# Edge phase: paired transposes and row-split first edge layer, with degree normalisation done once per two batches

A Trainium2 kernel in raw Bass, reviewed for correctness before it was run.

## The reference

~~~python
import numpy as np
import jax
import jax.numpy as jnp
def _softmax(x, axis=-1):
    return jax.nn.softmax(x, axis=axis)
def _gelu(x):
    return jax.nn.gelu(x, approximate=True)
def _silu(x):
    return jax.nn.silu(x)
def _sigmoid(x):
    return jax.nn.sigmoid(x)
def _layernorm(x, axis=-1, eps=1e-05):
    m = jnp.mean(x, axis=axis, keepdims=True)
    v = jnp.var(x, axis=axis, keepdims=True)
    return (x - m) / jnp.sqrt(v + eps)
def _scatter_add(tgt, idx, src, axis=0):
    return tgt.at[idx].add(src)
def _segment_sum(src, seg, n):
    return jax.ops.segment_sum(src, seg, n)
kernel_name = 'mk_gnn_resnorm_d1_gnn_r64_a62aba'
def setup_inputs(seed: int=0):
    np.random.seed(seed)
    _w = jnp.asarray
    def _rec_inputs():
        import jax
        import jax.numpy as jnp
        _gk = jax.random.key(seed)
        x = -0.0003713 + 1 * jax.random.normal(jax.random.fold_in(_gk, 1), (100000, 128), jnp.float32)
        src = jax.random.randint(jax.random.fold_in(_gk, 2), (50000,), 0, 100000, jnp.int32)
        dst = jnp.minimum((100000 * jax.random.uniform(jax.random.fold_in(_gk, 3), (50000,)) ** 2.0).astype(jnp.int32), 99999)
        _o = jnp.argsort(dst, stable=True)
        src = src[_o]
        dst = dst[_o]
        edge_attr_64 = 0.000155561 + 1.00019 * jax.random.normal(jax.random.fold_in(_gk, 11), (50000, 64), jnp.float32)
        return (x, src, dst, edge_attr_64)
    x, src, dst, edge_attr_64 = _rec_inputs()
    def _L0_gnn_setup():
        import jax, jax.numpy as jnp
        import numpy as np
        N, E, D, ED = (100000, 9375, 128, 64)
        RMS_EPS = 1.1920929e-07
        DEG_POWER = 0.5
        key = jax.random.key(seed)
        ks = jax.random.split(key, 12)
        s = 0.05
        return {'x': jax.random.normal(ks[0], (N, D), jnp.float32), 'edge_index': jax.random.randint(ks[1], (2, E), 0, N, jnp.int32), 'edge_attr': jax.random.normal(ks[2], (E, ED), jnp.float32), 'W1n': jax.random.normal(ks[3], (D, D), jnp.float32) * s, 'b1n': jnp.zeros((D,), jnp.float32), 'W2n': jax.random.normal(ks[4], (D, D), jnp.float32) * s, 'b2n': jnp.zeros((D,), jnp.float32), 'W1e': jax.random.normal(ks[5], (ED, D), jnp.float32) * s, 'b1e': jnp.zeros((D,), jnp.float32), 'W2e': jax.random.normal(ks[6], (D, D), jnp.float32) * s, 'b2e': jnp.zeros((D,), jnp.float32), 'gin_eps': jnp.float32(0.0), 'rms_w': jnp.ones((D,), jnp.float32)}
    _L0_gnn_all = _L0_gnn_setup()
    _L0_gnn_in = {k: v for k, v in _L0_gnn_all.items() if k in ('W1n', 'b1n', 'W2n', 'b2n', 'W1e', 'b1e', 'W2e', 'b2e', 'gin_eps', 'rms_w')}
    del _L0_gnn_all
    return {'x': x, 'src': src, 'dst': dst, 'edge_attr_64': edge_attr_64, 'L0_gnn_W1n': _L0_gnn_in['W1n'], 'L0_gnn_b1n': _L0_gnn_in['b1n'], 'L0_gnn_W2n': _L0_gnn_in['W2n'], 'L0_gnn_b2n': _L0_gnn_in['b2n'], 'L0_gnn_W1e': _L0_gnn_in['W1e'], 'L0_gnn_b1e': _L0_gnn_in['b1e'], 'L0_gnn_W2e': _L0_gnn_in['W2e'], 'L0_gnn_b2e': _L0_gnn_in['b2e'], 'L0_gnn_gin_eps': _L0_gnn_in['gin_eps'], 'L0_gnn_rms_w': _L0_gnn_in['rms_w']}
def reference(x, src, dst, edge_attr_64, L0_gnn_W1n, L0_gnn_b1n, L0_gnn_W2n, L0_gnn_b2n, L0_gnn_W1e, L0_gnn_b1e, L0_gnn_W2e, L0_gnn_b2e, L0_gnn_gin_eps, L0_gnn_rms_w):
    import jax
    import jax.numpy as jnp
    def _L0_gnn_ref(x, edge_index, edge_attr, W1n, b1n, W2n, b2n, W1e, b1e, W2e, b2e, gin_eps, rms_w):
        import jax, jax.numpy as jnp
        import numpy as np
        N, E, D, ED = (100000, 9375, 128, 64)
        RMS_EPS = 1.1920929e-07
        DEG_POWER = 0.5
        src, dst = (edge_index[0], edge_index[1])
        n = x.shape[0]
        deg = jnp.maximum(jnp.zeros((n,), x.dtype).at[dst].add(1.0), 1.0)
        edge_weight = (deg[src] * deg[dst]) ** (-DEG_POWER)
        edge_msg = jax.nn.relu(edge_attr @ W1e + b1e) @ W2e + b2e
        messages = (x[src] + edge_msg) * edge_weight[:, None]
        agg = jax.ops.segment_sum(messages, dst, num_segments=n)
        combined = (1.0 + gin_eps) * x + agg
        h = jax.nn.relu(combined @ W1n + b1n) @ W2n + b2n
        out = h + x
        out = out * jax.lax.rsqrt(jnp.mean(out * out, axis=-1, keepdims=True) + RMS_EPS) * rms_w
        return out
    edge_index = jnp.stack([src, dst])
    x = _layernorm(x + _L0_gnn_ref(x, edge_index, edge_attr_64, L0_gnn_W1n, L0_gnn_b1n, L0_gnn_W2n, L0_gnn_b2n, L0_gnn_W1e, L0_gnn_b1e, L0_gnn_W2e, L0_gnn_b2e, L0_gnn_gin_eps, L0_gnn_rms_w), axis=-1)
    return x
_drawn_inputs = setup_inputs
def setup_inputs(seed=0):
    import zlib
    import numpy as np
    out = dict(_drawn_inputs(seed))
    spreads = {'L0_gnn_b1n': (0.0, 0.413),
     'L0_gnn_b2n': (0.0, 0.1),
     'L0_gnn_b1e': (0.0, 2.0),
     'L0_gnn_b2e': (0.0, 2.0),
     'L0_gnn_rms_w': (1.0, 0.2)}
    factors = {'edge_attr_64': 6.833, 'L0_gnn_W1e': 6.826, 'L0_gnn_W2e': 5.415}
    for name, (base, spread) in spreads.items():
        noise = np.random.default_rng([zlib.crc32(name.encode()), seed]).standard_normal(out[name].shape)
        drawn = base * np.exp(spread * noise) if base else spread * noise
        out[name] = jnp.asarray(drawn.astype(out[name].dtype))
    for name, factor in factors.items():
        out[name] = (out[name] * factor).astype(out[name].dtype)
    return out
~~~

## The kernel before

This version passed the check below.

Parts that the change does not touch are left out, as marked.

~~~python
import concourse.bass as bass
from concourse import mybir
from contextlib import ExitStack
class Count:
    def __init__(self, i, per, base, first=1, last=2):
        self.i, self.per, self.base, self.first, self.last = i, per, base, first, last
    def __add__(self, k):
        return Count(self.i, self.per, self.base + k, self.first, self.last)
    def __sub__(self, k):
        return Count(self.i, self.per, self.base - k, self.first, self.last)
    def __mul__(self, k):
        return Count(self.i, self.per * k, self.base * k, self.first, self.last)
    def __floordiv__(self, k):
        assert self.per % k == 0
        return Count(self.i, self.per // k, self.base // k, self.first, self.last)
    def below(self, limit):
        lo, hi = self.per * self.first + self.base, self.per * (self.last - 1) + self.base
        assert hi < limit or lo >= limit
        return hi < limit
    def value(self):
        return self.i * self.per + self.base if self.base >= 0 else self.i * self.per - -self.base
def build(nc, x, src, dst, edge_attr, W1n, b1n, W2n, b2n, W1e, b1e, W2e, b2e, gin_eps, rms_w, out):
    f32 = mybir.dt.float32
    bf16 = mybir.dt.bfloat16
    f16 = mybir.dt.float16
    i32 = mybir.dt.int32
    ALU = mybir.AluOpType
    ACT = mybir.ActivationFunctionType
    P = 128
    N, D = x.shape
    E, ED = edge_attr.shape
    RMS_EPS = 1.1920929e-07
    EPS_FLOOR = 1e-12
    LN_EPS = 1e-05
    TB = 4
    W = TB * P
    G = 7
    T = -(-E // (P * G * 2 * TB)) * G * 2 * TB
    TG = T // G
    SEG = P * TG
    BATCHES = T // TB
    GB = TG // TB
    PAIRS = BATCHES // 2
    REST = E - (G - 1) * SEG
    FULL_P, LAST_T = REST // TG, REST % TG
    assert 0 < FULL_P < P and 0 < LAST_T and TG % TB == 0 and BATCHES % 2 == 0
    NO_NODE = 2 * N
    XS = 34
    ER = 4
    SUMP = 4
    SPILL_LAG = 7
    CHUNK = 14
    STAGES = 3
    CHUNKS = T // CHUNK
    assert TG % CHUNK == 0 and T % CHUNK == 0
    DR = 4
    JOIN_STEP = 5
    JOIN_AT = 8
    ROWS = FULL_P // 32 * 32
    SKIP = 1000000.0
    BIG = 65536.0
    LOW = 2 * P
    HIGH = -(-N // LOW)
    HIGH += HIGH % 2
    CS = 4
    LISTS_AT, TURN_AT, JOINS_AT, OPS = 3, 36, 42, 2
    CHUNK_BITS = 2
    KCH = 1 << CHUNK_BITS
    KEYS = KCH * P
    HIGHS = -(-N // KEYS)
    DIGIT = 2048
    CANDS = -(-E // DIGIT)
    COLS = HIGHS + CANDS
    assert COLS <= W // 2 and 2 * HIGH <= HIGHS * KCH and HIGH <= W and DIGIT * CANDS < 65504
    assert E < 65504 and (N + P) * 2 < 2 ** 24
    NPP = N // P
    NREM = N - NPP * P
    BN = 16
    SPB = BN // TB
    BROWS = BN * P
    BLOCKS = -(-N // BROWS)
    LASTC = (N - (BLOCKS - 1) * BROWS) // P
    assert 0 < LASTC < BN and NREM
    STEPS = SPB * BLOCKS
    XR, AR = 4, 4
    RR, ZR = 4, 16
    OUT_LAG = 6
    OR = 4
    SPLIT = BLOCKS - 4
    ALONE = 128
    assert ALONE % (SPB * XR) == 0 and ALONE <= SPLIT * SPB
    agg_d = nc.dram_tensor("agg_scratch", (N + P, D), f32)
    agg_rows = agg_d[:, :]
    key_d = nc.dram_tensor("src_key_scratch", (T * P,), f16)
    spill_d = nc.dram_tensor("sums_scratch", (P, T, D), f32)
    with ExitStack() as ctx:
        def sb(name, shape, dt=f32):
            return ctx.enter_context(nc.sbuf_tensor(name, shape, dt))
        def sem(name):
            return ctx.enter_context(nc.semaphore(name))
        def sems(name, n):
            return [sem(f"{name}{i}") for i in range(n)]
        ident = sb("ident", [P, P])
        iota_i = sb("iota_i", [P, HIGH], i32)
        iota_h = sb("iota_h", [P, HIGH], f16)
        key_i = sb("key_i", [P, KCH], i32)
        key_no = sb("key_no", [P, KCH])
        iota_x = sb("iota_x", [P, COLS], f16)
        ones_b = sb("ones_b", [P, P], bf16)
        w1e = sb("w1e", [ED, D])
        w2e = sb("w2e", [D, D])
        w1n = sb("w1n", [D, D])
        w2n = sb("w2n", [D, D])
        b1e_c = sb("b1e_c", [D, 1])
        b1n_c = sb("b1n_c", [D, 1])
        rms_b = sb("rms_b", [P, D])
        eps1 = sb("eps1", [P, 1])
        eps_abs = sb("eps_abs", [P, 1])
        eps_sign = sb("eps_sign", [P, 1])
        eps_inv = sb("eps_inv", [P, 1])
        rms_eps = sb("rms_eps", [P, 1])
        ln_eps = sb("ln_eps", [P, 1])
# ... lines 123 to 131 left out
        def sb(name, shape, dt=f32):
            return counting.enter_context(nc.sbuf_tensor(name, shape, dt))
# ... lines 134 to 139 left out
        def sb(name, shape, dt=f32):
            return listing.enter_context(nc.sbuf_tensor(name, shape, dt))
# ... lines 142 to 144 left out
        def sb(name, shape, dt=f32):
            return ctx.enter_context(nc.sbuf_tensor(name, shape, dt))
        staged = sb("staged", [P, STAGES, CHUNK, D])
        persistent, early = ctx, ctx.enter_context(ExitStack())
        def sb(name, shape, dt=f32):
            return early.enter_context(nc.sbuf_tensor(name, shape, dt))
# ... lines 151 to 158 left out
        dst_f = sb("dst_f", [P, G, TG + 2])
        high_b = sb("high_b", [BATCHES, W], f16)
        low_m = sb("low_m", [P, P])
        up_m = sb("up_m", [P, P])
# ... lines 163 to 165 left out
        flags = sb("flags", [P, 2, G])
        fin_f = sb("fin_f", [P, G])
        block_i = sb("block_i", [1, BLOCKS], i32)
        block_f = sb("block_f", [1, BLOCKS])
        thr_f = sb("thr_f", [1, BLOCKS])
        tops_i = sb("tops_i", [1, G - 1], i32)
        tops_f = sb("tops_f", [1, G - 1])
        src_x = sb("src_x", [P, T], i32)
        src_top = sb("src_top", [P, T])
        cont = sb("cont", [P, T])
        length = sb("length", [P, T])
        deg = sb("deg", [P, DR, TB])
        root = sb("root", [P, 2, TB])
        ds = sb("ds", [P, 2, TB])
        digits = sb("digits", [P, KCH, COLS], f16)
        ea = sb("ea", [P, ER, 2 * TB, ED])
        highq = sb("highq", [P, ER, 2 * W], f16)
        stepping = early.enter_context(ExitStack())
        def sb(name, shape, dt=f32):
            return stepping.enter_context(nc.sbuf_tensor(name, shape, dt))
        steps = sb("steps", [P, CS, TB, LOW], f16)
        stepping.close()
        def sb(name, shape, dt=f32):
            return early.enter_context(nc.sbuf_tensor(name, shape, dt))
        picks = sb("picks", [P, 2, KCH, W], f16)
        summing = early.enter_context(ExitStack())
        def sb(name, shape, dt=f32):
            return summing.enter_context(nc.sbuf_tensor(name, shape, dt))
        oh_hi = sb("oh_hi", [P, CS, TB, HIGH], f16)
        cnt = sb("cnt", [P, 2, HIGH])
        cnt_i = sb("cnt_i", [P, 2, HIGH], i32)
# ... lines 197 to 202 left out
        cand_i = sb("cand_i", [P, CANDS], i32)
        cand_part_i = sb("cand_part_i", [P, 2, CANDS], i32)
        cand_key = sb("cand_key", [P, CANDS])
        cand_new = sb("cand_new", [P, CANDS])
        cand_own = sb("cand_own", [P, CANDS])
        cand_len = sb("cand_len", [P, CANDS])
        cand_len_i = sb("cand_len_i", [P, CANDS], i32)
        cand_low_i = sb("cand_low_i", [P, CANDS], i32)
        summing.close()
        def sb(name, shape, dt=f32):
            return early.enter_context(nc.sbuf_tensor(name, shape, dt))
        sums = sb("sums", [P, SUMP, 2 * TB, D])
        picked = sb("picked", [P, TB, COLS], f16)
        weights = sb("weights", [P, 2, TB, D])
        eaT = sb("eaT", [ED, 2, W])
        he = sb("he", [P, 2, W])
        msg = sb("msg", [P, 2, TB, D])
        early.close()
        def sb(name, shape, dt=f32):
            return persistent.enter_context(nc.sbuf_tensor(name, shape, dt))
        xn = sb("xn", [P, XR, BN, D])
        on = sb("on", [P, OR, BN, D])
        res = sb("res", [P, RR, TB, D])
        ag = sb("ag", [P, AR, BN, D])
        z = sb("z", [P, ZR, TB, D])
        cT = sb("cT", [P, 2, W])
        hn = sb("hn", [P, 2, W])
# ... lines 230 to 244 left out
        ps = [ctx.enter_context(nc.psum_tensor(f"bank{i}", [P, 512], f32)) for i in range(8)]
# ... lines 246 to 281 left out
        lists_ready = sem("lists_ready")
        ea_in = sems("ea_in", ER)
        xs_in = sems("xs_in", XS)
        highq_in = sems("highq_in", ER)
        picks_ready = sem("picks_ready")
        first_counted = sem("first_counted")
        second_counted = sem("second_counted")
        first_picked = sem("first_picked")
        deg_picked = sem("deg_picked")
        deg_floored = sem("deg_floored")
        deg_ready = sem("deg_ready")
        root_ready = sem("root_ready")
        ds_ready = sem("ds_ready")
        eaT_done = sem("eaT_done")
        eaT_ready = sem("eaT_ready")
        h_done = sem("h_done")
        h_ready = sem("h_ready")
        m_done = sem("m_done")
        msg_ready = sem("msg_ready")
        weighed = sem("weighed")
        summed = sem("summed")
        spilled = sems("spilled", 2)
# ... lines 304 to 386 left out
                return min(STEPS + 4 - lag + 2 * (i - STEPS - 4), i - near)
            return [(m, m) for m in range(reached(n), min(reached(n + 1), STEPS))]
        def block_loads(B, ring):
            return (B // ring + 1 + (isinstance(B, int) and B == BLOCKS - 1)) * 16
        def ag_landed(B, slot):
            return block_loads(B, AR) - 16 * (slot == 0)
        def place(n, u):
            return n // SPB, (u // SPB) % XR, (u // SPB) % AR, (u % SPB) * TB
        ZERO_FIRST, ZERO_THEN = 8, 20
        ZERO_AHEAD = len(agg_zeroed)
        ZERO_TILES = -(-NPP // BN)
        ZERO_DMAS = ZERO_TILES + 2
        WEIGHTS = 8
        COUNTS = ((0, 1), (6, 7))
        def count_bank(b, j):
            return ps[COUNTS[b % 2][j // 2]][:, j % 2 * (W // 2):j % 2 * (W // 2) + COLS]
        DST_DMAS = G + 2
        ROW_BANKS = ((2, 3), (4, 5), (6, 7))
        def pair_rows(q):
            return max(0, min(2 * TB, LAST_T - q * 2 * TB)) if q * 2 < GB else 0
        def ea_dmas(q):
            return 1 if q * 2 >= GB else 3 if pair_rows(q) else 2
        def ea_loaded(b):
            q = b // 2
            return 16 * sum(ea_dmas(k) for k in range(q % ER, q + 1, ER))
        ag_zero = agg_d[0:NPP * P, :].rearrange("(p i) d -> p i d", p=P)
        def block_rows(t, B):
# ... lines 414 to 421 left out
        def _(sp):
# ... lines 423 to 426 left out
            sp.wait_ge(src_padded, 1)
            src_rows(ROWS, FULL_P, 0, TG, src_first)
            src_rows(FULL_P, FULL_P + 1, 0, LAST_T, src_first)
            for s in range(1, G):
                src_rows(0, P, s, TG, src_rest)
            sp.wait_ge(zero_set, 1)
            def zero(first, last):
                for k in range(first, min(last, ZERO_TILES)):
                    c, w = k * BN, min(BN, NPP - k * BN)
                    need(sp, agg_zeroed[k % ZERO_AHEAD], 16 * (k // ZERO_AHEAD))
                    sp.dma_start(ag_zero[:, c:c + w, :], zeros[:, 0:w, :]).then_inc(agg_zeroed[k % ZERO_AHEAD], 16)
            zero(0, 2)
            for o, i in ((w1e[:, :], W1e), (w2e[:, :], W2e), (w1n[:, :], W1n), (w2n[:, :], W2n),
                         (b1e_c[:, :], b1e.rearrange("(p o) -> p o", o=1)),
                         (b1n_c[:, :], b1n.rearrange("(p o) -> p o", o=1)),
                         (rms_b[:, :], rms_w.rearrange("(o d) -> o d", o=1).partition_broadcast(P)),
                         (eps1[:, :], gin_eps.rearrange("(o d) -> o d", o=1).partition_broadcast(P))):
                sp.dma_start(o, i).then_inc(wts_in, 16)
            sp.dma_start(tops_i[:, :], bass.AP(dst.tensor, SEG - 1, [[SEG, 1], [SEG, G - 1]]),
                         allow_slow_non_contiguous=True).then_inc(tops_in, 16)
            sp.dma_start(cand_i[:, :], bass.AP(dst.tensor, 0, [[0, P], [DIGIT, CANDS]]),
                         allow_slow_non_contiguous=True).then_inc(cand_in, 16)
            for k, b2 in ((0, b2e), (1, b2n)):
                sp.dma_start(bias_r[:, k, :], b2.rearrange("(o d) -> o d", o=1).partition_broadcast(3)).then_inc(bias_in, 16)
            zero(2, ZERO_FIRST)
# ... lines 452 to 454 left out
            def row_loads(q):
                need(sp, picks_ready, (q - ER + 1) * 2)
                sp.dma_start(highq[:, q % ER, :],
                             key_d[q * 2 * W:(q + 1) * 2 * W].rearrange("(o c) -> o c", o=1).partition_broadcast(P)
                             ).then_inc(highq_in[q % ER], 16)
            def edge_loads(q):
                s, first, v = q * 2 // GB, q * 2 * TB % TG, pair_rows(q)
                def rows(lo, hi, n):
                    sp.dma_start(ea[lo:hi, q % ER, 0:n, :].rearrange("p t d -> p (t d)"),
                                 bass.AP(edge_attr.tensor, ((G - 1 - s) * SEG + lo * TG + first) * ED,
                                         [[TG * ED, hi - lo], [1, n * ED]])).then_inc(ea_in[q % ER], 16)
                need(sp, eaT_done, (q - ER + 1) * 2)
                if s > 0:
                    rows(0, P, 2 * TB)
# ... lines 469 to 478 left out
            sp.wait_ge(ea_padded, 1)
            for q in range(ER):
                row_loads(q)
                edge_loads(q)
            zero(ZERO_THEN, ZERO_TILES)
            sp.dma_start(agg_d[NPP * P:N, :], zeros[0:NREM, 0, :]).then_inc(agg_zeroed[ZERO_TILES % ZERO_AHEAD], 16)
            sp.dma_start(agg_d[N:N + P, :], zeros[:, 0, :]).then_inc(agg_zeroed[(ZERO_TILES + 1) % ZERO_AHEAD], 16)
            for q in range(ER, PAIRS):
                edge_loads(q)
                row_loads(q)
# ... lines 489 to 535 left out
        def _(pool):
# ... lines 537 to 555 left out
            COUNT_LEAD = 16
# ... lines 557 to 590 left out
            def join(s):
# ... lines 592 to 598 left out
                pool.indirect_dma_start(out=agg_rows, out_offset=bass.IndirectOffsetOnAxis(ap=fin_i[:, s:s + 1], axis=0),
                                        in_=joined[:, s, :], in_offset=None, bounds_check=N + P - 1,
                                        oob_is_err=True, compute_op=ALU.add).then_inc(group_done, 16)
            def scatter_on(t):
                if t >= TG and t % TG == JOIN_AT:
# ... lines 604 to 651 left out
        def _(act):
# ... lines 653 to 663 left out
            act.wait_ge(consts, 4)
            act.activation(iota_h[:, :], iota_i[:, :], ACT.Copy).then_inc(iota_set, 1)
            act.wait_ge(src_parts, 1)
            act.activation(src_key[:, :], src_key_i[:, :], ACT.Copy).then_inc(src_cols, 1)
            act.activation(src_top[:, :], src_top_i[:, :], ACT.Copy).then_inc(src_cols, 1)
            act.wait_ge(high_turned, 1)
            act.activation(high_b[:, :], ps[2][0:BATCHES, :], ACT.Copy).then_inc(high_ready, 1)
            act.wait_ge(dst_in, DST_DMAS * 16)
            act.activation(dst_f[:, :, :], dst_x[:, :, :], ACT.Copy).then_inc(dst_set, 1)
            act.wait_ge(dst_cols, 1)
            act.wait_ge(iota_set, 1)
            def count_step(b, u):
                s = u % CS
                need(act, counted, b - CS + 1)
                for j in range(TB - 1):
                    act.activation(steps[:, s, j, :], iota_h[:, 0:LOW], ACT.Sign,
                                   bias=dst_step[:, bass.ds(at(b * TB + j), 1)]).then_inc(steps_ready, 1)
            run(act, BATCHES, CS, count_step)
            def take_inputs(b, u):
                act.wait_ge(eaT_done, at(b + 1))
                need(act, h_done, b - 1)
                act.activation(eaT[:, u % 2, :], ps[2][0:ED, :], ACT.Copy).then_inc(eaT_ready, 1)
            def edge_step(b):
                m, r = b - 3, (b - 3) % 2
                if 0 <= m < BATCHES:
                    act.wait_ge(root_ready, m + 1)
                    need(act, weighed, m - 1)
                    act.activation(ds[:, r, :], root[:, r, :], ACT.Copy, scale=eps_inv[:, 0:1]).then_inc(ds_ready, 1)
                if b < BATCHES:
                    act.wait_ge(h_done, b + 1)
                    need(act, m_done, b - 1)
                    act.activation(he[:, b % 2, :], ps[3][:, :], ACT.Relu, bias=b1e_c[:, 0:1]).then_inc(h_ready, 1)
                if 0 <= m < BATCHES:
                    act.wait_ge(msg_ready, m + 1)
                    act.wait_ge(ds_ready, m + 1)
                    need(act, summed, (m - 1) * TB)
                    for j in range(TB):
                        last = act.activation(weights[:, r, j, :], msg[:, r, j, :], ACT.Copy,
                                              scale=ds[:, r, j:j + 1])
                    last.then_inc(weighed, 1)
                if b + 1 < BATCHES:
                    take_inputs(b + 1, b + 1)
                m, r = b - 2, (b - 2) % 2
                if 0 <= m < BATCHES:
                    act.wait_ge(deg_ready, m + 1)
                    need(act, ds_ready, m - 1)
                    act.activation(root[:, r, :], deg[:, m % DR, :], ACT.Sqrt).then_inc(root_ready, 1)
                if b >= GB + JOIN_STEP and (b - JOIN_STEP) % GB == 0:
                    s = (b - JOIN_STEP) // GB - 1
                    act.wait_ge(tails_summed, s + 1)
                    act.activation(joined[:, s, :], ps[3][:, 0:D], ACT.Copy).then_inc(joined_ready, 1)
            act.wait_ge(eps_ready, 1)
            act.wait_ge(wts_in, 16 * WEIGHTS)
            take_inputs(0, 0)
            for b in range(BATCHES + JOIN_STEP + 1):
                edge_step(b)
            def root_variance(k, c):
                act.wait_ge(variance_ready, at(k + 1))
                need(act, rstd_ready, k - 1)
                act.activation(spread[:, c % 2, :], variance[:, c % 2, :], ACT.Sqrt, bias=ln_eps[:, 0:1],
                               scale=1.0 / D).then_inc(spread_ready, 1)
            def node_step(n, u):
                m, v, s = n - 6, (u - 6) % ZR, (u - 6) % 4
                if live(m, STEPS):
                    act.wait_ge(ssq_ready, at(m + 1))
                    need(act, z_ready, m - 3)
                    act.activation(rms[:, s, :], ssq[:, v // SPB, s * TB:s * TB + TB], ACT.Sqrt, bias=rms_eps[:, 0:1],
                                   scale=1.0 / D).then_inc(rms_ready, 1)
                m, s = n - 2, (u - 2) % 2
                if live(m, STEPS):
                    act.wait_ge(cT_done, at(m + 1))
                    need(act, hn_done, m - 1)
                    act.activation(cT[:, s, :], ps[s][:, :], ACT.Copy).then_inc(cT_ready, 1)
                m, s = n - 3, (u - 3) % 2
                if live(m, STEPS):
# ... lines 739 to 756 left out
                for m, w in scaled_steps(n, u, 20, 16):
# ... lines 758 to 762 left out
                    for j in range(TB - share, TB):
                        last = act.activation(on[:, o, h + j, :], z[:, v, j, :], ACT.Identity,
                                              bias=offset[:, v // SPB, h + j:h + j + 1],
                                              scale=rstd[:, v // SPB, h + j:h + j + 1])
                    if share:
                        last.then_inc(fin_last, 1)
# ... lines 769 to 772 left out
        def _(dve):
# ... lines 774 to 779 left out
            dve.memset(zeros[:, :, :], 0.0).then_inc(zero_set, 1)
            dve.memset(ea[ROWS:P, :, :, :], 0.0).then_inc(ea_padded, 1)
            dve.memset(rms_eps[:, :], RMS_EPS)
            link(dve.memset(ln_eps[:, :], LN_EPS * RMS_EPS))
# ... lines 784 to 878 left out
            def make_joins():
# ... lines 880 to 920 left out
                for k in range(CANDS):
                    c = (G - 1 - k * DIGIT // SEG) * TG + k * DIGIT % TG
                    last = dve.scalar_tensor_tensor(cand_own[:, k:k + 1], gidx[:, c:c + 1], k * DIGIT + 1.0, length[:, c:c + 1],
                                                    ALU.is_equal, ALU.mult)
                    yield
# ... lines 926 to 946 left out
                yield
                dve.tensor_copy(iota_x[:, 0:HIGHS], iota_h[:, 0:HIGHS])
                yield
                dve.memset(cand_new[:, 0:1], 1.0)
# ... lines 951 to 954 left out
                yield
                dve.tensor_copy(iota_x[:, HIGHS:COLS], cand_part_i[:, 1, :])
                yield
                dve.wait_ge(wts_in, 16 * WEIGHTS)
                link(dve.tensor_scalar(eps1[:, :], eps1[:, :], 1.0, None, ALU.add))
                yield
# ... lines 961 to 967 left out
                yield
                dve.tensor_scalar(w1n[:, :], w1n[:, :], eps1[:, 0:1], None, ALU.mult)
                yield
                dve.reciprocal(eps_inv[:, :], eps1[:, :]).then_inc(eps_ready, 1)
                yield
            lists, joins = make_lists(), make_joins()
# ... lines 974 to 1003 left out
            def pick_column(b, c):
                return dve.tensor_scalar(picks[:, b % 2, c, :], highq[:, b // 2 % ER, b % 2 * W:(b % 2 + 1) * W], key_no[:, c:c + 1], None, ALU.is_equal)
            def pick_columns(b):
                dve.wait_ge(highq_in[0], 16)
# ... lines 1008 to 1020 left out
            link(dve.tensor_scalar(digit_i[:, :, :], cnt_i[:, :, :], DIGIT - 1, None, ALU.bitwise_and))
            for half in range(2):
                dve.tensor_copy(digits[:, :, 0:HIGHS].rearrange("p (a f) h -> p f a h", f=2)[:, half, :, :],
                                digit_i[:, half, :].rearrange("p (h a) -> p a h", a=2))
            for c in range(KCH):
                last = dve.scalar_tensor_tensor(digits[:, c, HIGHS:COLS], cand_key[:, :], key_no[:, c:c + 1], cand_len[:, :],
                                                ALU.is_equal, ALU.mult)
            last.then_inc(digits_ready, 1)
            dve.memset(sums[:, SUMP - 1, 2 * TB - 1, :], 0.0)
            def degree(b, j):
                if j == 0:
                    dve.wait_ge(first_counted, b + 1)
                    need(dve, root_ready, b - DR + 1)
                if j == TB // 2:
                    dve.wait_ge(second_counted, b + 1)
                return dve.scalar_tensor_tensor(picked[:, j, :], iota_x[:, :], src_top[:, b * TB + j:b * TB + j + 1],
                                                count_bank(b, j), ALU.is_equal, ALU.mult,
                                                accum_out=deg[:, b % DR, j:j + 1])
            def floor_degrees(b):
                dve.wait_ge(deg_picked, b + 1)
                dve.scalar_tensor_tensor(deg[:, b % DR, :], deg[:, b % DR, :], 1.0, length[:, b * TB:(b + 1) * TB],
                                         ALU.max, ALU.mult).then_inc(deg_floored, 1)
            def invert_degrees(b):
                dve.wait_ge(deg_floored, b + 1)
                dve.reciprocal(deg[:, b % DR, :], deg[:, b % DR, :]).then_inc(deg_ready, 1)
            def sum_tile(b, j):
                t, q, k = b * TB + j, b // 2 % SUMP, b % 2 * TB + j
                if j == 0:
                    dve.wait_ge(weighed, b + 1)
                if k == 0 and b // 2 >= SUMP:
                    dve.wait_ge(spilled[b // 2 % 2], 16 * ((b // 2 - SUMP) // 2 + 1))
                    if b // 2 * 2 - 2 * SUMP + 2 in range(GB, BATCHES, GB):
                        dve.wait_ge(tails_summed, (b // 2 * 2 - 2 * SUMP + 2) // GB)
                need(dve, summed, t)
                dve.scalar_tensor_tensor(sums[:, q, k, :], sums[:, (q - (k == 0)) % SUMP, (k - 1) % (2 * TB), :],
                                         cont[:, t:t + 1], weights[:, b % 2, j, :],
                                         ALU.mult, ALU.add).then_inc(summed, 1)
            def messages(b):
                s = b % 2
                dve.wait_ge(xs_in[b % XS], (b // XS + 1) * 16 * TB)
                dve.wait_ge(m_done, b + 1)
                need(dve, weighed, b - 1)
                dve.tensor_tensor(msg[:, s, :, :].rearrange("p j d -> p (j d)"), ps[4 + s][:, :],
                                  xs[:, b % XS, :, :].rearrange("p j d -> p (j d)"), ALU.add).then_inc(msg_ready, 1)
            for b in range(BATCHES + 4):
                picking, found, mixed, adding = b + 1 < BATCHES, 0 <= b - 1 < BATCHES, 0 <= b - 2 < BATCHES, b >= 4
                if picking:
                    dve.wait_ge(highq_in[(b + 1) // 2 % ER], ((b + 1) // (2 * ER) + 1) * 16)
                    need(dve, second_counted, b)
                for c in range(3 + TB):
                    if picking and c < KCH:
                        column = pick_column(b + 1, c)
                        if c == KCH - 1:
                            column.then_inc(picks_ready, 1)
                    if found:
                        if c == 0:
                            degree(b - 1, 2)
                        if c == 1:
                            degree(b - 1, 3).then_inc(deg_picked, 1)
                        if c == 2:
                            floor_degrees(b - 1)
                        if c == 3:
                            invert_degrees(b - 1)
                    if b < BATCHES:
                        if c == 4:
                            degree(b, 0)
                        if c == 5:
                            degree(b, 1).then_inc(first_picked, 1)
                    if adding and 2 <= c < 2 + TB and (b - 4) * TB + c - 2 < T:
                        sum_tile(b - 4, c - 2)
                    if mixed and c == 2 + TB:
                        messages(b - 2)
            dve.tensor_copy(ps[6][:, :].rearrange("p (j d) -> p j d", d=D),
                            rms_b[:, :].unsqueeze(1).to_broadcast([P, TB, D])).then_inc(w_set, 1)
            dve.wait_ge(w_set, 1)
            def invert_spread(k, c):
                dve.wait_ge(spread_ready, at(k + 1))
                need(dve, fin_last, (k - 3) * SPB)
                dve.reciprocal(rstd[:, c, :], spread[:, c % 2, :]).then_inc(rstd_ready, 1)
            def set_offset(k, c):
                dve.wait_ge(rstd_ready, at(k + 1))
# ... lines 1102 to 1123 left out
            def node_step(n, u):
                m, s = n - 4, (u - 4) % RR
                if live(m, STEPS):
# ... lines 1127 to 1130 left out
                    dve.tensor_tensor(res[:, s, :, :].rearrange("p j d -> p (j d)"), ps[4 + s % 2][:, :],
                                      xn[:, xsl, h:h + TB, :].rearrange("p j d -> p (j d)"),
                                      ALU.add).then_inc(res_ready, 1)
                chain(n, u, 13, 1, True, set_variance)
                chain(n, u, 15, 3, True, set_offset)
                k, c = (n - 12) // SPB, ((u - 12) // SPB) % 2
                if u % SPB == 0 and live(k, BLOCKS):
# ... lines 1138 to 1164 left out
                if u % SPB == 2 and live(k, BLOCKS) and not late(k) and not (isinstance(k, int) and k == BLOCKS - 3):
                    set_offset(k, c)
                chain(n, u, 12, 0, True, part_means)
                chain(n, u, 14, 2, True, invert_spread)
                m, v = n - 7, (u - 7) % ZR
                if live(m, STEPS) and solo(m):
# ... lines 1171 to 1179 left out
                if live(m, STEPS) and not solo(m):
# ... lines 1181 to 1184 left out
                    dve.tensor_tensor(z[:, v, :, :].rearrange("p j d -> p (j d)"), ps[7][:, :],
                                      xsc[:, v % 2, :, :].rearrange("p j d -> p (j d)"), ALU.add).then_inc(z_ready, 1)
                chain(n, u, 12, 0, True, sum_parts)
                m, v = n - 18, (u - 18) % ZR
                if live(m, STEPS) and solo(m):
# ... lines 1190 to 1209 left out
        def _(pe):
# ... lines 1211 to 1238 left out
            pe.wait_ge(cand_found, 1)
            pe.matmul(ps[2][:, 0:CANDS], ones_f[:, :], cand_own[:, :], start=True, stop=True).then_inc(cand_summed, 1)
            pe.wait_ge(cnt_ready, 1)
            pe.matmul(ps[4][:, 0:HIGH], change[:, :], cnt[:, 0, :], start=True, stop=False)
            pe.matmul(ps[4][:, 0:HIGH], corner[:, 0, :], cnt[:, 1, :], start=False, stop=True)
            pe.matmul(ps[5][:, 0:HIGH], change[:, :], cnt[:, 1, :], start=True, stop=False)
            pe.matmul(ps[5][:, 0:HIGH], corner[:, 1, :], cnt[:, 0, :], start=False, stop=True).then_inc(cnt_turned, 1)
            pe.wait_ge(wts_in, 16 * WEIGHTS)
            def pick_counts(b, s, half):
                pe.wait_ge(picks_ready, b + 1)
                need(pe, deg_picked if half else first_picked, b - 1)
                for tile in range(half * TB // 2, (half + 1) * TB // 2):
                    for c in range(KCH):
                        last = pe.matmul(count_bank(b, tile), picks[:, s, c, tile * P:(tile + 1) * P], digits[:, c, :],
                                         start=c == 0, stop=c == KCH - 1)
                last.then_inc(second_counted if half else first_counted, 1)
            def turn_inputs(b, u):
                pe.wait_ge(ea_in[b // 2 % ER], ea_loaded(b))
                for j in range(TB):
                    last = pe.transpose(ps[2][0:ED, j * P:(j + 1) * P], ea[:, b // 2 % ER, b % 2 * TB + j, :],
                                        ident[:, :])
                last.then_inc(eaT_done, 1)
            def edge_step(b, u):
                s, r = u % 2, (u - 1) % 2
                if live(b, BATCHES):
                    pe.wait_ge(eaT_ready, at(b + 1))
                    need(pe, h_ready, b)
                    need(pe, joined_ready, (b - 1 - JOIN_STEP) // GB)
                    pe.matmul(ps[3][:, :], w1e[:, :], eaT[:, s, :], start=True, stop=True).then_inc(h_done, 1)
                if live(b + 1, BATCHES):
                    turn_inputs(b + 1, u + 1)
                if live(b, BATCHES):
                    pick_counts(b, s, 0)
                if live(b - 1, BATCHES):
                    need(pe, msg_ready, b - 2)
                    pe.matmul(ps[4 + r][:, :], ones_b[:, :], bias[:, 0, :, :].rearrange("p j d -> p (j d)"),
                              start=True, stop=False)
                    pe.wait_ge(h_ready, at(b))
                    for j in range(TB):
                        last = pe.matmul(ps[4 + r][:, j * P:(j + 1) * P], he[:, r, j * P:(j + 1) * P], w2e[:, :],
                                         start=False, stop=j == TB - 1)
                    last.then_inc(m_done, 1)
# ... lines 1281 to 1284 left out
            def join_tails(s, b):
                q, k = ((s + 1) * TG - 1) // (2 * TB) % SUMP, ((s + 1) * TG - 1) % (2 * TB)
                pe.wait_ge(summed, (s + 1) * TG)
                pe.wait_ge(h_ready, min(b + 1, BATCHES))
                pe.matmul(ps[3][:, 0:D], same[:, s, :], sums[:, q, k, :], start=True, stop=True
                          ).then_inc(tails_summed, 1)
            pe.wait_ge(consts, 11)
# ... lines 1292 to 1300 left out
            def node_step(n, u):
                m, s = n - 4, (u - 4) % 2
                if live(m, STEPS):
                    need(pe, res_ready, m - 1)
                    pe.matmul(ps[4 + s][:, :], ones_b[:, :], bias[:, 1, :, :].rearrange("p j d -> p (j d)"),
                              start=True, stop=False)
                    pe.wait_ge(hn_ready, at(m + 1))
                    for j in range(TB):
                        last = pe.matmul(ps[4 + s][:, j * P:(j + 1) * P], hn[:, s, j * P:(j + 1) * P], w2n[:, :],
                                         start=False, stop=j == TB - 1)
                    last.then_inc(o_done, 1)
                m, s = n - 1, (u - 1) % 2
                if live(m, STEPS):
# ... lines 1314 to 1316 left out
                    for j in range(TB):
                        pe.matmul(ps[s][:, j * P:(j + 1) * P], xn[:, xsl, h + j, :], ident[:, :], is_transpose=True,
                                  start=j == 0, stop=False)
                    if isinstance(m, int) and m < SPB:
# ... lines 1321 to 1323 left out
                    for j in range(TB):
                        last = pe.matmul(ps[s][:, j * P:(j + 1) * P], ag[:, asl, h + j, :], ident[:, :],
                                         is_transpose=True, start=False, stop=j == TB - 1)
                    last.then_inc(cT_done, 1)
                m, s = n - 2, (u - 2) % 2
                if live(m, STEPS):
                    pe.wait_ge(cT_ready, at(m + 1))
                    need(pe, hn_ready, m - 1)
                    pe.matmul(ps[2 + s][:, :], w1n[:, :], cT[:, s, :], start=True, stop=True).then_inc(hn_done, 1)
            run_nodes(pe, node_step, 4)
_INS = ['x', 'src', 'dst', 'edge_attr_64', 'L0_gnn_W1n', 'L0_gnn_b1n', 'L0_gnn_W2n', 'L0_gnn_b2n', 'L0_gnn_W1e',
        'L0_gnn_b1e', 'L0_gnn_W2e', 'L0_gnn_b2e', 'L0_gnn_gin_eps', 'L0_gnn_rms_w']
def kernel(**inputs):
# ... lines 1337 to 1342 left out
    for name in _INS:
# ... lines 1344 to 1346 left out
        args.append(nc.dram_tensor(f"in_{name}", a.shape, _mybir.dt.from_np(a.dtype), kind="ExternalInput").ap())
    out = nc.dram_tensor("out_0", arrays["in_x"].shape, _mybir.dt.float32, kind="ExternalOutput").ap()
# ... lines 1349 to 1352 left out
~~~

## The change

The change makes the edge phase issue fewer and fuller instructions. Two 64-wide edge-attribute tiles are transposed together into all 128 partitions, so the ScalarE copy out of PSUM covers 256 columns instead of 512. The first edge layer then runs as two 64-row matmuls against two stacked copies of `W1e`. The degree floor, reciprocal, square root and scaling run once per pair of batches on eight columns, with `root`, `ds`, `picked` and the semaphore counts adapted.

~~~diff
--- before.py
+++ after.py
@@ -106,9 +106,9 @@
         key_i = sb("key_i", [P, KCH], i32)
         key_no = sb("key_no", [P, KCH])
         iota_x = sb("iota_x", [P, COLS], f16)
         ones_b = sb("ones_b", [P, P], bf16)
-        w1e = sb("w1e", [ED, D])
+        w1e = sb("w1e", [2 * ED, D])
         w2e = sb("w2e", [D, D])
         w1n = sb("w1n", [D, D])
         w2n = sb("w2n", [D, D])
         b1e_c = sb("b1e_c", [D, 1])
@@ -174,10 +174,10 @@
         src_top = sb("src_top", [P, T])
         cont = sb("cont", [P, T])
         length = sb("length", [P, T])
         deg = sb("deg", [P, DR, TB])
-        root = sb("root", [P, 2, TB])
-        ds = sb("ds", [P, 2, TB])
+        root = sb("root", [P, 2 * TB])
+        ds = sb("ds", [P, 2, 2 * TB])
         digits = sb("digits", [P, KCH, COLS], f16)
         ea = sb("ea", [P, ER, 2 * TB, ED])
         highq = sb("highq", [P, ER, 2 * W], f16)
         stepping = early.enter_context(ExitStack())
@@ -211,11 +211,11 @@
         summing.close()
         def sb(name, shape, dt=f32):
             return early.enter_context(nc.sbuf_tensor(name, shape, dt))
         sums = sb("sums", [P, SUMP, 2 * TB, D])
-        picked = sb("picked", [P, TB, COLS], f16)
+        picked = sb("picked", [P, 2, TB, COLS], f16)
         weights = sb("weights", [P, 2, TB, D])
-        eaT = sb("eaT", [ED, 2, W])
+        eaT = sb("eaT", [2 * ED, 2, W // 2])
         he = sb("he", [P, 2, W])
         msg = sb("msg", [P, 2, TB, D])
         early.close()
         def sb(name, shape, dt=f32):
@@ -395,9 +395,9 @@
         ZERO_FIRST, ZERO_THEN = 8, 20
         ZERO_AHEAD = len(agg_zeroed)
         ZERO_TILES = -(-NPP // BN)
         ZERO_DMAS = ZERO_TILES + 2
-        WEIGHTS = 8
+        WEIGHTS = 9
         COUNTS = ((0, 1), (6, 7))
         def count_bank(b, j):
             return ps[COUNTS[b % 2][j // 2]][:, j % 2 * (W // 2):j % 2 * (W // 2) + COLS]
         DST_DMAS = G + 2
@@ -435,9 +435,9 @@
                     c, w = k * BN, min(BN, NPP - k * BN)
                     need(sp, agg_zeroed[k % ZERO_AHEAD], 16 * (k // ZERO_AHEAD))
                     sp.dma_start(ag_zero[:, c:c + w, :], zeros[:, 0:w, :]).then_inc(agg_zeroed[k % ZERO_AHEAD], 16)
             zero(0, 2)
-            for o, i in ((w1e[:, :], W1e), (w2e[:, :], W2e), (w1n[:, :], W1n), (w2n[:, :], W2n),
+            for o, i in ((w1e[0:ED, :], W1e), (w1e[ED:2 * ED, :], W1e), (w2e[:, :], W2e), (w1n[:, :], W1n), (w2n[:, :], W2n),
                          (b1e_c[:, :], b1e.rearrange("(p o) -> p o", o=1)),
                          (b1n_c[:, :], b1n.rearrange("(p o) -> p o", o=1)),
                          (rms_b[:, :], rms_w.rearrange("(o d) -> o d", o=1).partition_broadcast(P)),
                          (eps1[:, :], gin_eps.rearrange("(o d) -> o d", o=1).partition_broadcast(P))):
@@ -681,34 +681,34 @@
             run(act, BATCHES, CS, count_step)
             def take_inputs(b, u):
                 act.wait_ge(eaT_done, at(b + 1))
                 need(act, h_done, b - 1)
-                act.activation(eaT[:, u % 2, :], ps[2][0:ED, :], ACT.Copy).then_inc(eaT_ready, 1)
+                act.activation(eaT[:, u % 2, :], ps[2][:, 0:W // 2], ACT.Copy).then_inc(eaT_ready, 1)
             def edge_step(b):
                 m, r = b - 3, (b - 3) % 2
-                if 0 <= m < BATCHES:
-                    act.wait_ge(root_ready, m + 1)
-                    need(act, weighed, m - 1)
-                    act.activation(ds[:, r, :], root[:, r, :], ACT.Copy, scale=eps_inv[:, 0:1]).then_inc(ds_ready, 1)
                 if b < BATCHES:
                     act.wait_ge(h_done, b + 1)
                     need(act, m_done, b - 1)
                     act.activation(he[:, b % 2, :], ps[3][:, :], ACT.Relu, bias=b1e_c[:, 0:1]).then_inc(h_ready, 1)
+                if 0 <= m < BATCHES and r == 0:
+                    q = m // 2
+                    act.wait_ge(deg_ready, q + 1)
+                    need(act, ds_ready, q)
+                    act.activation(root[:, :], deg[:, m % DR:m % DR + 2, :].rearrange("p b j -> p (b j)"), ACT.Sqrt
+                                   ).then_inc(root_ready, 1)
+                    act.wait_ge(root_ready, q + 1)
+                    need(act, weighed, m - 2)
+                    act.activation(ds[:, q % 2, :], root[:, :], ACT.Copy, scale=eps_inv[:, 0:1]).then_inc(ds_ready, 1)
                 if 0 <= m < BATCHES:
                     act.wait_ge(msg_ready, m + 1)
-                    act.wait_ge(ds_ready, m + 1)
+                    act.wait_ge(ds_ready, m // 2 + 1)
                     need(act, summed, (m - 1) * TB)
                     for j in range(TB):
                         last = act.activation(weights[:, r, j, :], msg[:, r, j, :], ACT.Copy,
-                                              scale=ds[:, r, j:j + 1])
+                                              scale=ds[:, m // 2 % 2, r * TB + j:r * TB + j + 1])
                     last.then_inc(weighed, 1)
                 if b + 1 < BATCHES:
                     take_inputs(b + 1, b + 1)
-                m, r = b - 2, (b - 2) % 2
-                if 0 <= m < BATCHES:
-                    act.wait_ge(deg_ready, m + 1)
-                    need(act, ds_ready, m - 1)
-                    act.activation(root[:, r, :], deg[:, m % DR, :], ACT.Sqrt).then_inc(root_ready, 1)
                 if b >= GB + JOIN_STEP and (b - JOIN_STEP) % GB == 0:
                     s = (b - JOIN_STEP) // GB - 1
                     act.wait_ge(tails_summed, s + 1)
                     act.activation(joined[:, s, :], ps[3][:, 0:D], ACT.Copy).then_inc(joined_ready, 1)
@@ -1029,21 +1029,23 @@
             dve.memset(sums[:, SUMP - 1, 2 * TB - 1, :], 0.0)
             def degree(b, j):
                 if j == 0:
                     dve.wait_ge(first_counted, b + 1)
-                    need(dve, root_ready, b - DR + 1)
+                    need(dve, root_ready, (b - DR) // 2 + 1)
                 if j == TB // 2:
                     dve.wait_ge(second_counted, b + 1)
-                return dve.scalar_tensor_tensor(picked[:, j, :], iota_x[:, :], src_top[:, b * TB + j:b * TB + j + 1],
+                return dve.scalar_tensor_tensor(picked[:, b % 2, j, :], iota_x[:, :], src_top[:, b * TB + j:b * TB + j + 1],
                                                 count_bank(b, j), ALU.is_equal, ALU.mult,
                                                 accum_out=deg[:, b % DR, j:j + 1])
+            def pair_degrees(b):
+                return deg[:, (b - 1) % DR:(b - 1) % DR + 2, :].rearrange("p b j -> p (b j)")
             def floor_degrees(b):
                 dve.wait_ge(deg_picked, b + 1)
-                dve.scalar_tensor_tensor(deg[:, b % DR, :], deg[:, b % DR, :], 1.0, length[:, b * TB:(b + 1) * TB],
+                dve.scalar_tensor_tensor(pair_degrees(b), pair_degrees(b), 1.0, length[:, (b - 1) * TB:(b + 1) * TB],
                                          ALU.max, ALU.mult).then_inc(deg_floored, 1)
             def invert_degrees(b):
-                dve.wait_ge(deg_floored, b + 1)
-                dve.reciprocal(deg[:, b % DR, :], deg[:, b % DR, :]).then_inc(deg_ready, 1)
+                dve.wait_ge(deg_floored, b // 2 + 1)
+                dve.reciprocal(pair_degrees(b), pair_degrees(b)).then_inc(deg_ready, 1)
             def sum_tile(b, j):
                 t, q, k = b * TB + j, b // 2 % SUMP, b % 2 * TB + j
                 if j == 0:
                     dve.wait_ge(weighed, b + 1)
@@ -1076,11 +1078,11 @@
                         if c == 0:
                             degree(b - 1, 2)
                         if c == 1:
                             degree(b - 1, 3).then_inc(deg_picked, 1)
-                        if c == 2:
+                        if c == 2 and b % 2 == 0:
                             floor_degrees(b - 1)
-                        if c == 3:
+                        if c == 3 and b % 2 == 0:
                             invert_degrees(b - 1)
                     if b < BATCHES:
                         if c == 4:
                             degree(b, 0)
@@ -1253,19 +1255,23 @@
                                          start=c == 0, stop=c == KCH - 1)
                 last.then_inc(second_counted if half else first_counted, 1)
             def turn_inputs(b, u):
                 pe.wait_ge(ea_in[b // 2 % ER], ea_loaded(b))
-                for j in range(TB):
-                    last = pe.transpose(ps[2][0:ED, j * P:(j + 1) * P], ea[:, b // 2 % ER, b % 2 * TB + j, :],
+                for j in range(0, TB, 2):
+                    last = pe.transpose(ps[2][:, j // 2 * P:(j // 2 + 1) * P],
+                                        ea[:, b // 2 % ER, b % 2 * TB + j:b % 2 * TB + j + 2, :].rearrange("p t d -> p (t d)"),
                                         ident[:, :])
                 last.then_inc(eaT_done, 1)
             def edge_step(b, u):
                 s, r = u % 2, (u - 1) % 2
                 if live(b, BATCHES):
                     pe.wait_ge(eaT_ready, at(b + 1))
                     need(pe, h_ready, b)
                     need(pe, joined_ready, (b - 1 - JOIN_STEP) // GB)
-                    pe.matmul(ps[3][:, :], w1e[:, :], eaT[:, s, :], start=True, stop=True).then_inc(h_done, 1)
+                    for f in range(2):
+                        last = pe.matmul(ps[3][:, :].rearrange("p (a f e) -> p f a e", f=2, e=P)[:, f, :, :],
+                                         w1e[f * ED:(f + 1) * ED, :], eaT[f * ED:(f + 1) * ED, s, :], start=True, stop=True)
+                    last.then_inc(h_done, 1)
                 if live(b + 1, BATCHES):
                     turn_inputs(b + 1, u + 1)
                 if live(b, BATCHES):
                     pick_counts(b, s, 0)
~~~

## The check

The check is the build for the chip, then a run in the instruction-level simulator with its race detector on. The run must end, and the outputs must be finite and agree with the reference within bounds. The ways it can end:

A. it passes
B. a data race: two accesses to the same memory (SBUF, PSUM or DRAM) that nothing orders, a PSUM bank conflict among them
C. a semaphore race: a wait that different increments can meet, or an increment or clear that is not ordered with a wait and can change what the wait sees
D. deadlock or hang: instructions wait on each other for ever, whether the build finds the cycle, the simulator stops, or the run times out
E. NaN or inf turns up in an output or on the way
F. wrong values: finite, but they differ from the reference by more than the check allows
G. a read of memory that was never written or still holds another tile's data, or an access out of bounds
H. the build refuses the kernel: no space, an operand or instruction that the hardware rules do not allow, or a check of the builder such as low-precision accumulation
I. the chip stops the program with an error

## The review, before the run

Constants: T=392, BATCHES=98, GB=14, DR=4, COLS=221.

**First edge layer, `ps[3]`.** This place deserves the least trust. The two matmuls read partitions 0–63 and 64–127, so they occupy different row tiles, and both write every partition of bank 3. Nothing separates them except PE program order. The Trainium skill's PSUM page says that writes from different row tiles into one bank and quadrant can collide on silicon. The columns are disjoint (`a*256 + f*128 + e`), and both instructions sit in one in-order stream. A detector that works on bytes, or between engines, should stay silent; one that models row-tile overlap would report a bank conflict.

The second `start=True` clears written-bits but not data, and the first group is already closed. `pick_counts` did the same before the change, with two closed groups per bank.

**Shapes.** The output view is [128, 2, 128] against a 256-column moving operand. Element counts agree, but ranks differ. Other calls flatten to equal ranks, so a strict builder check could refuse this.

**Layout.** The transposed partition is `f*64+d` and the column is `a*128+e`. The product lands at column `(2a+f)*128+e`, which is tile j=2a+f, as `he` expects. Both halves of `w1e` are loaded. Nine DMAs match `WEIGHTS = 9`, and the visible waits use that name.

**`ps[2]` and `eaT`.** Two 128×128 transposes fill all of `ps[2][:, 0:256]` before it is read. PE waits `eaT_ready >= b+1` before `turn_inputs(b+1)`. ACT waits `eaT_done`, and needs `h_done >= b-1` before reusing an `eaT` slot. `h_done` sits on the second matmul, so it covers both.

**`deg`.** Pairs are finished at even DVE trips 2..98, for batches 1, 3, …, 97, which gives 49 increments of `deg_floored` and `deg_ready`. The slices start at slot 0 or 2 and never wrap. `floor_degrees` waits `deg_picked >= b+1`, which covers both batches. Reuse of slot b%4 needs `root_ready >= (b-DR)//2+1`, exactly the pair containing batch b-4.

**`picked`.** The floor wait now comes on alternate trips. For odd b, `degree(b,0)` follows the previous trip's wait `deg_picked >= b-1`, which covers batch b-2, the last user of that half. For even b, `degree(b,0)` follows this trip's wait `>= b`. The later columns are covered too. The doubled buffer is what makes this safe.

**`root` and `ds`.** `root` is single, and `need(act, ds_ready, q)` protects it. `ds` slot q%2 was last read by batches m-4 and m-3, and `weighed >= m-2` covers both. Weights wait `ds_ready >= m//2+1` and index `r*TB+j` correctly.

**Deadlock.** ACT step s=2q+3 needs `deg_ready` from DVE trip 2q+2=s-1, and `msg_ready` from the same trip. DVE trip b needs `root_ready` from ACT step b-1 at the latest, and `weighed` from step b-1. PE step b-1 needs `h_ready` and `eaT_ready` from ACT step b-2. Each of these edges points backwards. At the tail, ACT's last pair is q=48 at step 99, and its loop reaches 103.

**Space and overlays.** `picked` grows 1768 bytes per partition, `ds` grows 32 and `eaT` shrinks 2048, so together these shrink slightly. `w1e` keeps its 512 bytes per partition. `eaT` and `weights` move over the closed `summing` region, and ACT writes `eaT` slot 0 early. The new `eaT` byte range lies inside the old one, but it now spans all partitions and slot 0 moves. The sizes on the omitted lines cannot be checked, so a small risk of an overlay race remains.

**Uninitialised data.** `ea` coverage, padding and load waits are unchanged; the transposes read the same bytes in wider pieces.

**Numerics.** K stays 64 per product, fp32 throughout, and the degree operations use the same operators and order.

Chances: A 70%, B 14%, C 1%, D 3%, E 1%, F 3%, G 1%, H 6%, I 1%.

Forecast: A.

## The result

The version failed with a data race.

~~~text
PsumBankConflict: PSUM bank conflict (core 0): PE WRITE(bank3) and the earlier PE WRITE(bank3) both use PSUM bank 3, partitions 0-31, and nothing orders them: the earlier instruction is PE instruction #817 and engine PE is only synchronized with PE instructions through #816. PSUM collision: two Tensor Engine matmuls from different row tiles (stationary operands at SBUF partitions 0 and 64, tiling mode 64x128) write the same PSUM bank quadrant (partitions 0-127 and 0-127) without ordering. The PE array runs different row tiles of one tiling mode concurrently; on trn2 this is NRT error 1004 (PSUM_COLLISION) at 4 or more fp32 columns per matmul and silently wrong sums at 1-2 columns. Order the two with a semaphore wait, or put them on different banks. (neuron-cc's scheduler fences such pairs, in a pass concourse does not run; Tile serializes the accesses to each PSUM bank.)
Prior Instruction I-16895 :  PE Matmult wait:S[eaT_ready]>=1 out=[dt.float32@bank3_set:[[512, 128], [256, 2], [1, 128]]] in=[dt.float32@eaT_set:[[512, 64], [1, 256]], dt.float32@w1e_set:[[128, 64], [1, 128]]] start_tensor_calc=True stop_tensor_calc=True tile_size=(64, 128) tile_position=(0, 0) 
Current Instruction I-16896 :  PE Matmult out=[dt.float32@bank3_set+128:[[512, 128], [256, 2], [1, 128]]] in=[dt.float32@eaT_set+32768:[[512, 64], [1, 256]], dt.float32@w1e_set+8192:[[128, 64], [1, 128]]] start_tensor_calc=True stop_tensor_calc=True tile_size=(64, 128) tile_position=(64, 0)  update:S[h_done]++1
~~~

## The repair

A later version passed the same check. Against the failing version:

~~~diff
--- before.py
+++ after.py
@@ -391,23 +391,25 @@
         def ag_landed(B, slot):
             return block_loads(B, AR) - 16 * (slot == 0)
         def place(n, u):
             return n // SPB, (u // SPB) % XR, (u // SPB) % AR, (u % SPB) * TB
         ZERO_FIRST, ZERO_THEN = 8, 20
         ZERO_AHEAD = len(agg_zeroed)
         ZERO_TILES = -(-NPP // BN)
         ZERO_DMAS = ZERO_TILES + 2
         WEIGHTS = 9
-        COUNTS = ((0, 1), (6, 7))
+        COUNTS = (0, 1, 6)
         def count_bank(b, j):
-            return ps[COUNTS[b % 2][j // 2]][:, j % 2 * (W // 2):j % 2 * (W // 2) + COLS]
+            return ps[COUNTS[(2 * b + j // 2) % 3]][:, j % 2 * (W // 2):j % 2 * (W // 2) + COLS]
         DST_DMAS = G + 2
         ROW_BANKS = ((2, 3), (4, 5), (6, 7))
+        def h_bank(f):
+            return ps[7 if f else 3][:, 0:W // 2]
         def pair_rows(q):
             return max(0, min(2 * TB, LAST_T - q * 2 * TB)) if q * 2 < GB else 0
         def ea_dmas(q):
             return 1 if q * 2 >= GB else 3 if pair_rows(q) else 2
         def ea_loaded(b):
             q = b // 2
             return 16 * sum(ea_dmas(k) for k in range(q % ER, q + 1, ER))
         ag_zero = agg_d[0:NPP * P, :].rearrange("(p i) d -> p i d", p=P)
         def block_rows(t, B):
@@ -682,19 +684,22 @@
             def take_inputs(b, u):
                 act.wait_ge(eaT_done, at(b + 1))
                 need(act, h_done, b - 1)
                 act.activation(eaT[:, u % 2, :], ps[2][:, 0:W // 2], ACT.Copy).then_inc(eaT_ready, 1)
             def edge_step(b):
                 m, r = b - 3, (b - 3) % 2
                 if b < BATCHES:
                     act.wait_ge(h_done, b + 1)
                     need(act, m_done, b - 1)
-                    act.activation(he[:, b % 2, :], ps[3][:, :], ACT.Relu, bias=b1e_c[:, 0:1]).then_inc(h_ready, 1)
+                    for f in range(2):
+                        last = act.activation(he[:, b % 2, :].rearrange("p (a f e) -> p f a e", f=2, e=P)[:, f, :, :],
+                                              h_bank(f).rearrange("p (a e) -> p a e", e=P), ACT.Relu, bias=b1e_c[:, 0:1])
+                    last.then_inc(h_ready, 1)
                 if 0 <= m < BATCHES and r == 0:
                     q = m // 2
                     act.wait_ge(deg_ready, q + 1)
                     need(act, ds_ready, q)
                     act.activation(root[:, :], deg[:, m % DR:m % DR + 2, :].rearrange("p b j -> p (b j)"), ACT.Sqrt
                                    ).then_inc(root_ready, 1)
                     act.wait_ge(root_ready, q + 1)
                     need(act, weighed, m - 2)
                     act.activation(ds[:, q % 2, :], root[:, :], ACT.Copy, scale=eps_inv[:, 0:1]).then_inc(ds_ready, 1)
@@ -1242,19 +1247,19 @@
             pe.matmul(ps[2][:, 0:CANDS], ones_f[:, :], cand_own[:, :], start=True, stop=True).then_inc(cand_summed, 1)
             pe.wait_ge(cnt_ready, 1)
             pe.matmul(ps[4][:, 0:HIGH], change[:, :], cnt[:, 0, :], start=True, stop=False)
             pe.matmul(ps[4][:, 0:HIGH], corner[:, 0, :], cnt[:, 1, :], start=False, stop=True)
             pe.matmul(ps[5][:, 0:HIGH], change[:, :], cnt[:, 1, :], start=True, stop=False)
             pe.matmul(ps[5][:, 0:HIGH], corner[:, 1, :], cnt[:, 0, :], start=False, stop=True).then_inc(cnt_turned, 1)
             pe.wait_ge(wts_in, 16 * WEIGHTS)
             def pick_counts(b, s, half):
                 pe.wait_ge(picks_ready, b + 1)
-                need(pe, deg_picked if half else first_picked, b - 1)
+                need(pe, first_picked if half else deg_picked, b if half else b - 1)
                 for tile in range(half * TB // 2, (half + 1) * TB // 2):
                     for c in range(KCH):
                         last = pe.matmul(count_bank(b, tile), picks[:, s, c, tile * P:(tile + 1) * P], digits[:, c, :],
                                          start=c == 0, stop=c == KCH - 1)
                 last.then_inc(second_counted if half else first_counted, 1)
             def turn_inputs(b, u):
                 pe.wait_ge(ea_in[b // 2 % ER], ea_loaded(b))
                 for j in range(0, TB, 2):
                     last = pe.transpose(ps[2][:, j // 2 * P:(j // 2 + 1) * P],
@@ -1262,20 +1267,20 @@
                                         ident[:, :])
                 last.then_inc(eaT_done, 1)
             def edge_step(b, u):
                 s, r = u % 2, (u - 1) % 2
                 if live(b, BATCHES):
                     pe.wait_ge(eaT_ready, at(b + 1))
                     need(pe, h_ready, b)
                     need(pe, joined_ready, (b - 1 - JOIN_STEP) // GB)
                     for f in range(2):
-                        last = pe.matmul(ps[3][:, :].rearrange("p (a f e) -> p f a e", f=2, e=P)[:, f, :, :],
-                                         w1e[f * ED:(f + 1) * ED, :], eaT[f * ED:(f + 1) * ED, s, :], start=True, stop=True)
+                        last = pe.matmul(h_bank(f), w1e[f * ED:(f + 1) * ED, :], eaT[f * ED:(f + 1) * ED, s, :],
+                                         start=True, stop=True)
                     last.then_inc(h_done, 1)
                 if live(b + 1, BATCHES):
                     turn_inputs(b + 1, u + 1)
                 if live(b, BATCHES):
                     pick_counts(b, s, 0)
                 if live(b - 1, BATCHES):
                     need(pe, msg_ready, b - 2)
                     pe.matmul(ps[4 + r][:, :], ones_b[:, :], bias[:, 0, :, :].rearrange("p j d -> p (j d)"),
                               start=True, stop=False)
~~~

## Which parts matter

Each of these was run through the same check:

- only the part of the repair at lines 400 to 405 (from `COUNTS = ((0, 1), (6, 7))`) of the failing version: failed with a data race, as before
- only the part of the repair at lines 1251 to 1251 (from `need(pe, deg_picked if half else first_picked, b - 1)`) of the failing version: failed with a data race, as before
- the repair without its part at lines 691 to 691 (from `act.activation(he[:, b % 2, :], ps[3][:, :], ACT.Relu, bias=b1e_c[:, 0`) of the failing version: read memory that it had not written, or went out of bounds ("RuntimeError: Attempt to read data for psum tensor bank3 (id: 4) accessed memory that's partially uninitialized")
- the repair without its part at lines 1251 to 1251 (from `need(pe, deg_picked if half else first_picked, b - 1)`) of the failing version: failed with a data race ("PsumBankConflict: PSUM bank conflict (core 0): PE WRITE(bank0) and the earlier DVE READ(bank0) both use PSUM bank 0, partitions 0-31, and nothing orders them: the earlier instruction is DVE instruction #655 and engine PE is only synchronized with DVE instructions through #653. Two engines may not access one 2048-byte PSUM bank within the same 32-partition quadrant at the same time, reads included and whether or not their bytes overlap (here partitions 0-127 on DVE and 0-127 on PE): the bank is one single-ported RAM per partition and the hardware does not")
- the repair without its part at lines 1271 to 1272 (from `last = pe.matmul(ps[3][:, :].rearrange("p (a f e) -> p f a e", f=2, e=`) of the failing version: failed with a data race, as before

## Why

**The fault.** `edge_step` on PE now computes the first edge layer with two matmuls in a loop `for f in range(2)`. The operands are `w1e[f * ED:(f + 1) * ED, :]` and `eaT[f * ED:(f + 1) * ED, s, :]`. With `ED` = 64, f=0 reads partitions 0–63 and f=1 reads partitions 64–127. They therefore run as two row tiles, which the tool prints as `tile_position=(0, 0)` and `tile_position=(64, 0)` with `tile_size=(64, 128)`.

Both write `ps[3]` on all 128 partitions, in interleaved 128-column blocks. The second starts at `bank3_set+128`. No wait stands between them: only the first carries `wait:S[eaT_ready]>=1`, and only the second carries `update:S[h_done]++1`. That wait value is `at(b + 1)` for b=0, so the report comes from the first batch.

The detector treats different row tiles of one tiling mode as concurrent, so program order on PE does not count as ordering between these two. The earlier matmul is PE #817 and the later is known to follow PE only through #816. Disjoint columns do not help, because the conflict is counted per bank and quadrant. Before the change the first edge layer was a single K=64 matmul per batch at partitions 0–63, so it had no second row tile.

**The repair.** `h_bank(f)` sends f=0 to `ps[3][:, 0:W // 2]` and f=1 to `ps[7][:, 0:W // 2]`, and the matmuls at 1271–1272 use it. The two row tiles no longer share a bank, so this is a cure. Without that part the same race returns.

The other parts make the move possible.

- **Lines 400–405** define `h_bank` and free bank 7, which the counts had used. The count halves, numbered n = 2b + half, now rotate over banks 0, 1 and 6. Alone, this part changes nothing about the race.
- **Line 691** becomes two Relu reads, one per bank, which restore the interleaving in `he`. Without it ACT reads all of bank 3 while the first layer writes only half of it, and the run stops with "partially uninitialized".
- **Line 1251** follows from the ring of three. Half n reuses the bank of half n−3. For half 0 of batch b that is half 1 of batch b−2, so PE needs `deg_picked` at b−1. For half 1 it is half 0 of batch b−1, so PE needs `first_picked` at b.

Without line 1251, half 1 of batch 1 (n=3, bank 0) asks only for `deg_picked` at 0, which orders nothing. The wait `picks_ready` at 2 is met at c=3 of DVE trip 0, before `degree(0, 0)` and `degree(0, 1)` read bank 0 at c=4 and c=5. That fits the reported PE write against a DVE read on bank 0. Alone, line 1251 also leaves the original race.

**Not involved.** The paired transposes, the pairwise degree arithmetic, `root`, `ds`, the doubled `picked` and `WEIGHTS = 9` remain in the passing version.

**Not settled.** The tool also suggests a semaphore wait between the two matmuls in bank 3; that is not run. No run shows the repair without lines 400–405; by the code, `h_bank` would then be undefined.

## On a chip

By the measurements at hand it would be expected to do harm. The Trainium skill's page "PSUM — Partial Sum Buffer" reports that TensorE writes from different row tiles of one tiling mode into one bank and quadrant raise error 1004 at four or more fp32 columns per matmul, and these write 256 each; the tool message says the same. This kernel itself was not run on a chip.

## The review in hindsight

The review found the exact place and mechanism, called it the place that "deserves the least trust", and still gave B only 14% and forecast A.

The step that went wrong is "The columns are disjoint (`a*256 + f*128 + e`), and both instructions sit in one in-order stream. A detector that works on bytes, or between engines, should stay silent". It named a detector that models row-tile overlap as the alternative, yet weighed the forecast towards the weaker one without grounds. The check lists a PSUM bank conflict under B, and the rule the review had just cited is stated per bank and quadrant. Disjoint columns could not close the suspicion.

Program order could not close it either, since that same rule concerns two writes from one engine. The review had itself noted, rightly, that "Nothing separates them except PE program order": the only increment is `last.then_inc(h_done, 1)` after the loop.

The remark that "`pick_counts` did the same before the change" holds for closed accumulation groups but says nothing about row tiles. Its stationary operand `picks[:, s, c, tile * P:(tile + 1) * P]` spans all 128 partitions. `pick_counts` thus gave no precedent for two row tiles in one bank.

The accounts of `deg`, `picked`, `root`, `ds` and the deadlock edges agree with the later passing version, which keeps those parts.

## What to carry to other kernels

When one matmul is split into several with stationary operands at different start partitions, list each one's row tile and output bank; two row tiles of one tiling mode may not write one bank and quadrant unordered, even with disjoint columns and on one engine. The entry for combined row and column tiling on the Trainium skill's page "TensorE: Matmul & The Clock Gate" sends the outputs to as many PSUM banks as there are row tiles. When a bank is taken from a ring to make room, work out anew which earlier use each slot now follows and which semaphore covers it: here going from four count banks to three swapped the two semaphores and raised one of the two counts.
